# A change to a kernel

A Trainium2 kernel in raw Bass. Each change is traced through the code before it is run; then its result is given, and at the end why.

## The inputs

The reference program's inputs, by name, type and shape:

~~~text
x: float32 [6250, 256]
src: int32 [200000]
dst: int32 [200000]
edge_attr_96: float32 [200000, 96]
L0_gnn_u: float32 [8, 64]
L0_gnn_W1: float32 [608, 1024]
L0_gnn_b1: float32 [1024]
L0_gnn_W2: float32 [1024, 256]
L0_gnn_b2: float32 [256]
L0_mix_W_qkv: float32 [256, 768]
L0_mix_b_qkv: float32 [768]
L0_mix_W_out: float32 [256, 256]
L0_mix_b_out: float32 [256]
L0_ffn_attention_mask: float32 [8, 1, 1, 512]
L0_ffn_wr: float32 [256, 1]
L0_ffn_br: float32 [1]
L0_ffn_w1: float32 [256, 1024]
L0_ffn_b1: float32 [1024]
L0_ffn_w2: float32 [1024, 256]
L0_ffn_b2: float32 [256]
~~~

## The kernel

This version passes the check below. Parts that the changes do not touch are left out, as marked.

~~~python
import numpy as np
import concourse.bass as bass
from concourse import mybir
from concourse.alu_op_type import AluOpType as ALU
from contextlib import ExitStack
ACT = mybir.ActivationFunctionType
f32 = mybir.dt.float32
i32 = mybir.dt.int32
f32r = mybir.dt.float32r
FMAX = float(np.finfo(np.float32).max)
P = 128
NODES, NF = 6250, 256
EDGES, EF = 200000, 96
HID = 1024
GF = 64
TILES = -(-NODES // P)
GT = 4
GROUPS = TILES // GT
LAST = NODES - (TILES - 1) * P
# ... lines 20 to 27 left out
SEL = NODES // 2 - 1
STILES = -(-SEL // P)
SGROUPS = STILES // GT
SLAST = SEL - (STILES - 1) * P
TAIL = 3 * EF - 2 * P
AW = 2 * P + 3 * TAIL
# ... lines 34 to 36 left out
BATCH = 7
EPS = 1e-5
KF = NF // P
DIG = 15
DTOP = 7
ROUNDS = 7
LB = 512
LBLOCKS = -(-STILES * P // LB)
LT = LB // P
KH = HID // P
YROW = NF + 8
TR = 3 * TAIL + 2
# ... lines 49 to 60 left out
def build(nc, x, dstp, edges, u, W1, b1, W2, b2, Wqkv, bqkv, Wout, bout, wr, br, w1, fb1, w2, fb2, out):
    dram = lambda n, s, d=f32: nc.dram_tensor(n, s, d).ap()
    xT_d = dram("xT_d", (GROUPS + 1, P, KF, GT * P))
# ... lines 64 to 66 left out
    base_d = dram("base_d", (NODES, NF))
    att_d = dram("att_d", (NODES, NF))
    yrow_d = dram("yrow_d", (NODES, YROW))
    keep = ExitStack()
    with keep:
        ksb = lambda n, s, d=f32: keep.enter_context(nc.sbuf_tensor(n, s, d))
# ... lines 73 to 79 left out
        idx = ksb("idx", [P, 3, TILES], i32)
        iHead, iTail, iScan = (idx[:, i, :] for i in range(3))
        ic = [ksb(f"ic{i}", [P, 3, GT], i32) for i in range(2)]
# ... lines 83 to 87 left out
        wgt = ksb("wgt", [P, TILES])
# ... lines 89 to 91 left out
        s_out = keep.enter_context(nc.semaphore("d_out"))
# ... lines 93 to 99 left out
        with ExitStack() as ctx:
# ... lines 101 to 172 left out
            wrb = sb("wrb", [P, NF + 1])
            tailT = sb("tailT", [TR, GT * P], f32r)
# ... lines 175 to 307 left out
            s_fs = sem("s_fs")
# ... lines 309 to 313 left out
            s_t2 = sem("s_t2")
# ... lines 315 to 407 left out
            psA, psH, psO = psT, psQ + psKx, [psR, psC]
            psN, psP, psL, psI = psT[0], psT[1], [psR, psC], psKx[1]
            psY, psG, psF = psT, psQ + psKx, [psR, psC]
# ... lines 411 to 419 left out
            def gather_raw(e, nt, rows, done):
                for t in range(nt):
                    for i, to in enumerate((graw[e][0:rows, t, 0:4, :], graw[e][0:rows, t, 4:8, :])):
                        nc.gpsimd.indirect_dma_start(
# ... lines 424 to 432 stand in the diff
                    engine.wait_ge(s_g0[t], 16)
                elif t == 0:
                    engine.wait_ge(s_g[g % 2], 16 * GT * ((g - 1) // 2) + 16 * chosen(g)[0])
# ... lines 436 to 439 left out
            def gather_scan(e, nt, rows, done):
                for t in range(nt):
                    nc.gpsimd.indirect_dma_start(
                        out=grow[e][0:rows, t, :], out_offset=None, in_=scan_d,
                        in_offset=bass.IndirectOffsetOnAxis(ap=ic[e][0:rows, 2, t:t + 1], axis=0)).then_inc(done, 16)
            bs = dcur[:, 0:GT * NF].bitcast(f32).rearrange("p (t f) -> p t f", t=GT)
# ... lines 446 to 457 stand in the diff
            block = ctx.enter_context(nc.Block())
            @block.sync
            def _(sp):
# ... lines 461 to 491 left out
                for c in range(36, CHUNKS):
# ... lines 493 to 501 left out
                    elif c == 42:
                        for i in range(3):
                            sp.dma_start(rW1t[i * TAIL:(i + 1) * TAIL, :], W1[4 * P:4 * P + TAIL, :]).then_inc(s_wl[5], 16)
                        sp.dma_start(ub[0:GF, :], W1[NF + 3 * EF:NF + 3 * EF + GF, :]).then_inc(s_wl[5], 16)
# ... lines 506 to 533 stand in the diff
                    with sp.Fori(1, 5) as h:
                        for e in range(2):
                            turn(h * 2 + e, e)
# ... lines 537 to 547 left out
            def _(pool):
                nc.gpsimd.memset(ident[:, :], 0.0).then_inc(s_id, 1)
                pool.wait_ge(s_id, 1)
                nc.gpsimd.affine_select(out=ident[:, :], in_=ident[:, :], compare_op=ALU.not_equal, fill=1.0, base=0,
                                        pattern=[[-1, P]], channel_multiplier=1).then_inc(s_const, 1)
# ... lines 553 to 589 left out
                nc.gpsimd.indirect_dma_start(out=fix[:, :], out_offset=None, in_=scan_d,
                                             in_offset=bass.IndirectOffsetOnAxis(ap=fixi[:, 0:1], axis=0)).then_inc(s_fix, 16)
# ... lines 592 to 616 stand in the diff
                    add_attention(0, 0, 32)
                    add_attention(1, 1, 32)
                    gather(3, 1)
                    add_attention(2, 0, 64)
                    with pool.Fori(2, 6) as h:
                        gather(h * 2, 0)
                        add_attention(h * 2 - 1, 1, h * 32)
                        gather(h * 2 + 1, 1)
# ... lines 625 to 649 stand in the diff
                        gather(g)
                    for g in range(SGROUPS + 1):
                        scatter(g)
                        if g + 2 <= SGROUPS:
                            gather(g + 2)
                    pool.wait_ge(s_out, 16 * STILES)
                last_network()
            @block.vector
            def _(dve):
# ... lines 659 to 876 left out
                def repair():
# ... lines 878 to 880 left out
# ... lines 881 to 889 stand in the diff
                        each = lambda s_: s_[r, cols].rearrange("p (t o) -> p t o", o=1)
                        if part == 0:
                            if isinstance(g, int) and g == 0:
# ... lines 893 to 914 left out
# ... lines 915 to 921 stand in the diff
# ... lines 922 to 925 left out
                            nc.vector.tensor_tensor(agg[r, ts, 2 * EF:3 * EF], asum, each(rcnt).broadcast_to([rows, nt, EF]), ALU.mult).then_inc(s_as, 1)
                            for i in range(2):
                                lo = 3 * EF + i * TAIL
# ... lines 929 to 965 stand in the diff
# ... lines 966 to 971 left out
# ... lines 972 to 978 stand in the diff
# ... lines 979 to 984 left out
# ... lines 985 to 1008 stand in the diff
# ... lines 1009 to 1012 left out
# ... lines 1013 to 1018 stand in the diff
                        aggregates_low(0, t)
                    def turn(g, e, h):
                        nxt = not isinstance(g, int) or g < GROUPS
                        for m in range(KH):
                            relu_low(g, m)
                            if m < 5 and nxt:
# ... lines 1025 to 1041 stand in the diff
                        variances(g)
                    for g in range(2):
                        turn(g, g, 0)
                    with dve.Fori(1, 5) as h:
                        for e in range(2):
# ... lines 1047 to 1056 stand in the diff
                    ins.then_inc(s_cv, 1)
                    dve.wait_ge(s_cv, nc_[0])
                def selection_constants():
                    dve.wait_ge(s_iota, 4)
                    cstep(nc.vector.tensor_copy(num[:, :], numi[:, :]))
                    cstep(nc.vector.tensor_scalar(dtop[:, :], num[:, 0:DTOP], float(1 << 28), None, ALU.mult))
                    for i in range(ROUNDS):
                        cstep(nc.vector.tensor_scalar(digs[:, i, :], num[:, :], float(1 << (24 - 4 * i)), None, ALU.mult))
                    cstep(nc.vector.tensor_scalar(offs[:, :], num[:, 0:LBLOCKS], -float(LB), float(LB), ALU.mult, ALU.add))
                    cstep(nc.vector.tensor_copy(cand[:, 0:DTOP], dtop[:, :]))
                    cstep(nc.vector.tensor_scalar(valid[:, :], node[:, :], float(NODES), None, ALU.is_lt))
                    cstep(nc.vector.tensor_scalar(outside[:, :], valid[:, :], 1.0, None, ALU.subtract))
                    cstep(nc.vector.memset(cnt[:, :], 0.0))
                    cstep(nc.vector.memset(within[:, :, :], 1.0))
                    cstep(nc.vector.memset(within[:, 1, 0:1], 0.0))
                    cstep(nc.vector.memset(rank[:, 0:1], 0.0))
                    cstep(nc.vector.memset(rows_[:, P:P + 1], float(P)))
                    cstep(nc.vector.memset(rows_[0:1, P:P + 1], 0.0))
                    cstep(nc.vector.tensor_copy(tri_b[:, :], tri[:, :]))
                    cstep(nc.vector.tensor_copy(ones_b[:, :], ones[:, :]))
                node_stage()
                def selection():
# ... lines 1079 to 1127 left out
                    cstep(nc.vector.tensor_scalar(cumT[:, :], offs[0:TILES, :], psP[0:TILES, 3 * P:3 * P + 1], None, ALU.add))
# ... lines 1129 to 1138 stand in the diff
                        nc.vector.tensor_scalar(step_[:, b * LB:(b + 1) * LB], rf[0:TILES, :], cumT[:, b:b + 1], None, ALU.is_ge).then_inc(s_step, 1)
                    def ranked(b):
# ... lines 1141 to 1143 left out
                        nc.vector.scalar_tensor_tensor(below[b % 2][:, :], psL[b % 2][:, :], -float(b * LB), rf[:, :], ALU.add, ALU.is_le).then_inc(s_cmp, 1)
# ... lines 1145 to 1159 left out
                def last_network():
                    dve.wait_ge(s_fl, 9)
                    for g in range(SGROUPS + 1):
                        nt, rows = chosen(g)
                        n = slice(0, nt * rows)
                        for m in range(KH):
# ... lines 1166 to 1187 stand in the diff
                            nc.vector.scalar_tensor_tensor(res, psF[k % 2][0:rows, NF:2 * NF], gate, res, ALU.mult, ALU.add).then_inc(s_z, 1)
                            dve.wait_ge(s_z, written(g, t) - 1)
                            nc.vector.scalar_tensor_tensor(zo[0:rows, t, :], psF[k % 2][0:rows, 0:NF], gate, res, ALU.mult, ALU.add).then_inc(s_z, 1)
                            if t + 2 < after:
# ... lines 1192 to 1196 left out
            def _(act):
# ... lines 1198 to 1314 left out
                def turn(g):
                    nt, rows = shape(g)
                    after = shape(g + 1)[0] if g < GROUPS else 0
                    for t in range(GT):
                        if g >= 2:
                            keys(g - 2, t)
                        if t < nt:
                            squares(g, t)
                            base_rows(g, t)
                        if t + 2 < nt:
                            node_columns(g, t + 2)
                        for i in MIDDLE.get((g, t), ()):
                            middle(i)
                        for i in FINE.get((g, t), ()):
                            fine(i)
                    if g + 2 <= GROUPS:
                        nt2, rows2 = shape(g + 2)
                        act.dma_start(xg[g % 2][0:rows2, 0:nt2, :], x_group(g + 2, nt2, rows2)).then_inc(s_xg[g % 2], 16)
                    if g >= 1:
                        act.wait_ge(s_qTo, g * 16)
                    for t in range(GT):
                        if t < after:
                            normalise(g + 1, t)
                        if t < nt:
                            act.wait_ge(s_trq, g * GT + t + 1)
                            nc.scalar.copy(qT[:, :, t * P:t * P + rows],
                                           psT[(nt + t) % 2][:, 0:2 * P].rearrange("p (c n) -> p c n", c=KF)[:, :, 0:rows]).then_inc(s_evq, 1)
                    for t in range(min(after, 2)):
                        node_columns(g + 1, t)
                    act.wait_ge(s_evq, g * GT + nt)
                    act.dma_start(qT_d[bass.ds(g, 1), :, :, 0:nt * rows].rearrange("o p c n -> p (o c) n"), qT[:, :, 0:nt * rows]).then_inc(s_qTo, 16)
# ... lines 1346 to 1428 left out
                for e in range(2):
                    act.dma_start(xTr[e][:, :, :], xT_d[e:e + 1, :, :, :].rearrange("o p c n -> p (o c) n")).then_inc(s_ld[e], 16)
                    for to, src in ((bg[e], base_d), (tg[e], att_d)):
                        act.dma_start(to[:, :, :], src[e * GT * P:(e + 1) * GT * P, :].rearrange("(t p) f -> p t f", p=P)).then_inc(s_lb[e], 16)
                weights(GROUPS)
                def node_stage():
# ... lines 1435 to 1477 stand in the diff
                    nc.scalar.copy(xTs[0][:, :, :], xTr[0][:, :, :]).then_inc(s_xh, 1)
                    high_parts(0, 0, 0)
                    for g in range(2):
                        turn(g, g, 0)
                    with act.Fori(1, 5) as h:
                        for e in range(2):
                            turn(h * 2 + e, e, h)
# ... lines 1485 to 1491 stand in the diff
                    act.wait_ge(s_fw[0], 16)
                    nc.scalar.copy(F1[0][:, :, :], rF1[:, :, :]).then_inc(s_fh, 1)
                    act.wait_ge(s_fw[1], 48)
                    nc.scalar.copy(F2w[:, :, 0, :], rF2[:, :, :]).then_inc(s_fh, 1)
                    act.wait_ge(s_iota, 2)
                    nc.scalar.copy(rf[:, :], ri[:, :]).then_inc(s_fh, 1)
# ... lines 1498 to 1502 left out
                    nc.scalar.copy(f2b[:, :], psC[:, 0:NF]).then_inc(s_fl, 1)
                    nc.scalar.activation(gf[0][:, 0:1], ones[:, 0:1], ACT.Gelu_apprx_tanh)
                def last_network():
                    def y_high(g):
                        nt, rows = chosen(g)
# ... lines 1508 to 1516 stand in the diff
                        n = nt * rows
                        for m in range(KH):
# ... lines 1519 to 1522 left out
                            nc.scalar.activation(gf[m % 4][:, 0:n], psG[m % 4][:, 0:n], ACT.Gelu_apprx_tanh, bias=f1c[:, m:m + 1]).then_inc(s_ge, 1)
# ... lines 1524 to 1530 stand in the diff
                        if g < SGROUPS:
# ... lines 1532 to 1535 left out
            def _(pe):
# ... lines 1537 to 1613 left out
                def turn(g):
                    nt, rows = shape(g)
                    after = shape(g + 1)[0] if g < GROUPS else 0
                    for t in range(nt):
                        queries_and_keys(g, t)
                        base(g, t)
                        if t + 2 < nt:
                            transpose_nodes(g, t + 2)
                    for step_, t in (("k", 0), ("q", 0), ("q", 1), ("k", 1), ("q", 2), ("q", 3), ("k", 2), ("x", 0), ("x", 1), ("k", 3)):
                        if step_ == "k" and g >= 2:
                            key_products(g - 2, t)
                        elif step_ == "q" and t < nt:
                            transpose_queries(g, t)
                        elif step_ == "x" and t < after:
                            transpose_nodes(g + 1, t)
# ... lines 1629 to 1723 left out
                    tail_part(i)
# ... lines 1725 to 1755 stand in the diff
                    def hidden(g, begun=0):
                        pe.wait_ge(s_xl, g + 1)
                        for m in range(KH):
                            if m >= begun:
# ... lines 1760 to 1769 stand in the diff
                            ins = split_wide(nc, o, [h_[:, m, cols] for h_ in hT], W2w[:, m, :, :], m == 0, m == KH - 1)
# ... lines 1771 to 1779 stand in the diff
                    pe.wait_ge(s_wlo, LOWS + 4)
                    pe.wait_ge(s_xl, 1)
                    for m in range(4):
                        hidden_nodes(0, m)
                    pe.wait_ge(s_fixo, 2)
                    transposes(0, range(GT))
                    turn(0, 4)
                    with pe.Fori(1, 11) as g:
                        turn(g)
                    turn(11)
                    turn(12)
                node_stage()
                def selection():
                    def low_product(i):
                        hi, _, raw = low_piece(i)
# ... lines 1795 to 1825 left out
                def last_network():
                    def transposes(g, tiles):
# ... lines 1828 to 1844 stand in the diff
# ... lines 1845 to 1858 left out
                    for g in range(SGROUPS + 1):
                        nt, rows = chosen(g)
                        for m in range(2 if g == 0 else 0, KH):
                            hidden(g, m)
                        after = chosen(g + 1)[0] if g < SGROUPS else 0
# ... lines 1864 to 1870 stand in the diff
# ... lines 1871 to 1874 left out
                            ins.then_inc(s_f, 1)
# ... lines 1876 to 1901 left out
~~~

## The check

Each version is built for the chip and then run in the instruction-level simulator with its race detector on. The run must end, and the outputs must be finite and agree with the reference within bounds. A version can fail by a data race, a semaphore race, a deadlock, NaN or inf, wrong values, a read of memory that it has not written, or a refusal by the build. The simulator fills memory that was never written with NaN and refuses most reads of bytes that still belong to an earlier tile.

## Change 1, to the kernel above

~~~diff
--- before.py
+++ after.py
@@ -424,9 +424,10 @@
                             out=to.rearrange("p i f -> p (i f)"), out_offset=None, in_=raw_v,
                             in_offset=bass.IndirectOffsetOnAxis(ap=ic[e][0:rows, i, t:t + 1], axis=0)).then_inc(done, 16)
             def gather_chosen(g, t, done):
+                k = place(g) + t
                 nc.gpsimd.indirect_dma_start(
-                    out=yg[g % 2][0:chosen(g)[1], t, :], out_offset=None, in_=yrow_d,
-                    in_offset=bass.IndirectOffsetOnAxis(ap=lst[0:chosen(g)[1], g * GT + t:g * GT + t + 1], axis=0)).then_inc(done, 16)
+                    out=yg[g % 2][0:rows_at(k), t, :], out_offset=None, in_=yrow_d,
+                    in_offset=bass.IndirectOffsetOnAxis(ap=lst[0:rows_at(k), k:k + 1], axis=0)).then_inc(done, 16)
             FIRST = {2: (0,), 3: (1,), 4: (2,), 5: (3,)}
             def wait_chosen(engine, g, t):
                 if g == 0:
@@ -446,12 +447,22 @@
             qT1 = dprv[:, 0:KF * GT * P].bitcast(f32).rearrange("p (c n) -> p c n", c=KF)
             sq = (qT, qT1, xT, kc[:, 0:KF, :])
             stage = (bs, k2[0], xn[0][:, :, 0:NF], xn[1][:, :, 0:NF])
+            def part_of(g):
+                return (2, P) if isinstance(g, int) and g == GROUPS else (3, P) if isinstance(g, int) and g == GROUPS - 1 else (GT, P)
+            def begin(g):
+                return TILES - 2 if isinstance(g, int) and g == GROUPS else g * GT
+            def odd(g, t):
+                return (t + (TILES - 2 if isinstance(g, int) and g == GROUPS else 0)) % 2
             def shape(g):
                 return (1, LAST) if isinstance(g, int) and g == GROUPS else (GT, P)
             def chosen(g):
-                return (1, SLAST) if g == SGROUPS else (GT, P)
+                return (2, P) if g == SGROUPS else (3, P) if g == SGROUPS - 1 else (GT, P)
+            def place(g):
+                return STILES - 2 if g == SGROUPS else g * GT
+            def rows_at(k):
+                return SLAST if k == STILES - 1 else P
             def written(g, t):
-                return g * (3 * GT) + chosen(g)[0] + 2 * (t + 1)
+                return place(g) * 3 + chosen(g)[0] + 2 * (t + 1)
             def x_group(g, nt, rows):
                 return x[bass.ds(g * GT * P, nt * rows), :].rearrange("(t p) f -> p t f", p=rows)
             xs = [xn[0][:, :, 0:NF], xn[1][:, :, 0:NF], q2, k2[0]]
@@ -506,28 +517,36 @@
                         sp.dma_start(ub[GF:GF + 1, :], b1.rearrange("(a b) -> a b", a=1)).then_inc(s_wl[5], 16)
                 def node_stage():
                     def load(g, e):
-                        nt, rows = shape(g)
+                        nt, rows = part_of(g)
                         n = nt * rows
+                        if isinstance(g, int) and g == GROUPS:
+                            for t, (o, lo, n) in enumerate(((GROUPS - 1, (GT - 1) * P, P), (GROUPS, 0, LAST))):
+                                r0 = (begin(g) + t) * P
+                                sp.dma_start(xTr[e][:, :, t * P:t * P + n], xT_d[o:o + 1, :, :, lo:lo + n].rearrange("o p c n -> p (o c) n")).then_inc(s_ld[e], 16)
+                                sp.dma_start(bg[e][0:n, t, :], base_d[r0:r0 + n, :]).then_inc(s_lb[e], 16)
+                                sp.dma_start(tg[e][0:n, t, :], att_d[r0:r0 + n, :]).then_inc(s_lb[e], 16)
+                            return
                         sp.dma_start(xTr[e][:, :, 0:n], xT_d[bass.ds(g, 1), :, :, 0:n].rearrange("o p c n -> p (o c) n")).then_inc(s_ld[e], 16)
                         sp.dma_start(bg[e][0:rows, 0:nt, :],
                                      base_d[bass.ds(g * GT * P, n), :].rearrange("(t p) f -> p t f", p=rows)).then_inc(s_lb[e], 16)
                         sp.dma_start(tg[e][0:rows, 0:nt, :],
                                      att_d[bass.ds(g * GT * P, n), :].rearrange("(t p) f -> p t f", p=rows)).then_inc(s_lb[e], 16)
                     def store(g):
-                        nt, rows = shape(g)
+                        nt, _ = part_of(g)
                         for t in range(nt):
-                            r0 = bass.ds(g * GT * P + t * P, rows)
-                            sp.wait_ge(s_res, g * GT + t + 1)
+                            rows = LAST if isinstance(g, int) and g == GROUPS and t == 1 else P
+                            r0 = bass.ds(begin(g) * P + t * P, rows)
+                            sp.wait_ge(s_res, begin(g) + t + 1)
                             sp.dma_start(out[r0, :], xres[0:rows, t, :]).then_inc(s_st, 16)
-                            sp.wait_ge(s_fin, g * (GT * NFIN) + t * NFIN + NFIN)
+                            sp.wait_ge(s_fin, begin(g) * NFIN + t * NFIN + NFIN)
                             sp.dma_start(yrow_d[r0, :], yr[0:rows, t, :]).then_inc(s_st, 16)
                     def turn(g, e):
-                        nt, rows = shape(g)
+                        nt, rows = part_of(g)
                         if not isinstance(g, int) or g >= 1:
                             store(g - 1)
                         if not isinstance(g, int) or g + 2 <= GROUPS:
                             sp.wait_ge(s_xl, g + 1)
-                            sp.wait_ge(s_x2, g * (2 * GT) + 2 * nt)
+                            sp.wait_ge(s_x2, begin(g) * 2 + 2 * nt)
                             load(g + 2, e)
                     for g in range(2):
                         turn(g, g)
@@ -592,25 +611,33 @@
                 pool.wait_ge(s_fixo, 2)
                 nc.gpsimd.indirect_dma_start(out=scan_d, out_offset=bass.IndirectOffsetOnAxis(ap=fixi[:, 0:1], axis=0),
                                              in_=fix[:, :], in_offset=None).then_inc(s_fixs, 16)
+                pool.wait_ge(s_t2, TILES)
+                pool.wait_ge(s_fs, TILES)
+                nc.gpsimd.iota(numi[:, :], pattern=[[1, DIG]], base=1, channel_multiplier=0).then_inc(s_iota, 1)
+                nc.gpsimd.iota(ri[:, :], pattern=[[1, LB]], base=0, channel_multiplier=0).then_inc(s_iota, 1)
+                nc.gpsimd.memset(tri[:, :], 1.0).then_inc(s_iota, 1)
+                pool.wait_ge(s_iota, 3)
+                nc.gpsimd.affine_select(out=tri[:, :], in_=tri[:, :], compare_op=ALU.is_gt, fill=0.0, base=0,
+                                        pattern=[[1, P]], channel_multiplier=-1).then_inc(s_iota, 1)
                 pool.wait_ge(s_fixs, 16)
                 gather_scan(0, GT, P, s_g0s)
                 early(1, s_ga[1])
                 gather_scan(1, GT, P, s_ga[1])
                 def node_stage():
                     def gather(g, e):
-                        nt, rows = shape(g)
+                        nt, rows = part_of(g)
                         if not isinstance(g, int) or g >= 2:
                             pool.wait_ge(s_am, g * NAM - NAM)
                             pool.wait_ge(s_as, g * NAS - NAS)
                         if not isinstance(g, int) or g >= 3:
                             pool.wait_ge(s_o, g * GT - 2 * GT)
-                        nc.gpsimd.tensor_copy(ic[e][0:rows, :, 0:nt], idx[0:rows, :, bass.ds(g * GT, nt)]).then_inc(s_ic, 1)
+                        nc.gpsimd.tensor_copy(ic[e][0:rows, :, 0:nt], idx[0:rows, :, bass.ds(begin(g), nt)]).then_inc(s_ic, 1)
                         pool.wait_ge(s_ic, g * 2 - 1)
                         pool.sem_inc(s_ic, 1)
                         gather_raw(e, nt, rows, s_ga[e])
                         gather_scan(e, nt, rows, s_ga[e])
                     def add_attention(g, e, n):
-                        nt, rows = shape(g)
+                        nt, rows = part_of(g)
                         pool.wait_ge(s_lb[e], n)
                         nc.gpsimd.tensor_tensor(bg[e][0:rows, 0:nt, :], bg[e][0:rows, 0:nt, :], tg[e][0:rows, 0:nt, :], ALU.add).then_inc(s_bsum, 1)
                     gather(2, 0)
@@ -625,25 +652,20 @@
                         add_attention(h * 2, 0, h * 32 + 32)
                     gather(GROUPS, 0)
                     add_attention(GROUPS - 1, 1, 6 * 32)
-                    add_attention(GROUPS, 0, 7 * 32)
+                    add_attention(GROUPS, 0, 6 * 32 + 64)
                 node_stage()
-                nc.gpsimd.iota(numi[:, :], pattern=[[1, DIG]], base=1, channel_multiplier=0).then_inc(s_iota, 1)
-                nc.gpsimd.iota(ri[:, :], pattern=[[1, LB]], base=0, channel_multiplier=0).then_inc(s_iota, 1)
-                nc.gpsimd.memset(tri[:, :], 1.0).then_inc(s_iota, 1)
-                pool.wait_ge(s_iota, 3)
-                nc.gpsimd.affine_select(out=tri[:, :], in_=tri[:, :], compare_op=ALU.is_gt, fill=0.0, base=0,
-                                        pattern=[[1, P]], channel_multiplier=-1).then_inc(s_iota, 1)
                 def last_network():
                     def gather(g):
                         pool.wait_ge(s_lst, g + 1)
                         for t in range(chosen(g)[0]):
                             gather_chosen(g, t, s_g0[t] if g == 0 else s_g[g % 2])
                     def scatter(g):
-                        nt, rows = chosen(g)
-                        for t in range(nt):
+                        for t in range(chosen(g)[0]):
+                            k = place(g) + t
+                            rows = rows_at(k)
                             pool.wait_ge(s_z, written(g, t))
                             nc.gpsimd.indirect_dma_start(
-                                out=out, out_offset=bass.IndirectOffsetOnAxis(ap=lst[0:rows, g * GT + t:g * GT + t + 1], axis=0),
+                                out=out, out_offset=bass.IndirectOffsetOnAxis(ap=lst[0:rows, k:k + 1], axis=0),
                                 in_=zo[0:rows, t, :], in_offset=None).then_inc(s_out, 16)
                     pool.wait_ge(s_st, 32 * TILES)
                     for g in range(2):
@@ -881,9 +903,9 @@
                     nc.vector.tensor_tensor(fix[:, EF:AGG], fix[:, EF:AGG], psR[:, P:P + EF], ALU.add).then_inc(s_fixo, 1)
                 def node_stage():
                     def aggregate(g, e, h, part):
-                        nt, rows = shape(g)
+                        nt, rows = part_of(g)
                         r, ts = slice(0, rows), slice(0, nt)
-                        cols = bass.ds(g * GT, nt)
+                        cols = bass.ds(begin(g), nt)
                         am0, as0 = g * NAM, g * NAS
                         raw = graw[e][r, ts, 1:7, :]
                         msel, ksel = (s_[r, cols, :].rearrange("p t (i o) -> p t i o", o=1).broadcast_to([rows, nt, 6, EF]) for s_ in (mSel, kSel))
@@ -915,7 +937,7 @@
                         else:
                             am, asum = agg[r, ts, EF:2 * EF], agg[r, ts, 0:EF]
                             if not isinstance(g, int) or g >= 1:
-                                dve.wait_ge(s_A, g * GT)
+                                dve.wait_ge(s_A, begin(g))
                             dve.wait_ge(s_am, am0 + 4)
                             nc.vector.tensor_tensor(am, kept[r, ts, 0, :], kept[r, ts, 1, :], ALU.max).then_inc(s_am, 1)
                             dve.wait_ge(s_as, as0 + 4)
@@ -929,37 +951,37 @@
                                 nc.vector.tensor_tensor(agg[r, ts, lo:lo + TAIL], agg[r, ts, EF - TAIL:EF],
                                                         each(rcnt).broadcast_to([rows, nt, TAIL]), ALU.mult).then_inc(s_as, 1)
                     def aggregates_low(g, t):
-                        nt, rows = shape(g)
-                        dve.wait_ge(s_ah, g * (2 * GT) + 2 * t + 2)
+                        nt, rows = part_of(g)
+                        dve.wait_ge(s_ah, begin(g) * 2 + 2 * t + 2)
                         cols, r = slice(t * P, t * P + rows), slice(2 * TAIL, 3 * TAIL)
                         nc.vector.tensor_tensor(aggT[1][:, :, cols],
-                                                psA[t % 2][:, 0:2 * P].rearrange("p (c n) -> p c n", c=2)[:, :, 0:rows],
+                                                psA[odd(g, t)][:, 0:2 * P].rearrange("p (c n) -> p c n", c=2)[:, :, 0:rows],
                                                 aggT[0][:, :, cols].bitcast(f32), ALU.subtract).then_inc(s_al, 1)
-                        nc.vector.tensor_tensor(tailT[r, cols], psA[t % 2][r, 2 * P:2 * P + rows], tailT[r, cols].bitcast(f32),
+                        nc.vector.tensor_tensor(tailT[r, cols], psA[odd(g, t)][r, 2 * P:2 * P + rows], tailT[r, cols].bitcast(f32),
                                                 ALU.subtract).then_inc(s_al, 1)
                     def nodes_low(g, e):
-                        nt, rows = shape(g)
+                        nt, rows = part_of(g)
                         dve.wait_ge(s_xh, g + 1)
                         n = slice(0, nt * rows)
                         nc.vector.tensor_tensor(xTs[1][:, :, n], xTr[e][:, :, n], xTs[0][:, :, n].bitcast(f32), ALU.subtract).then_inc(s_xl, 1)
                     def relu_low(g, m):
-                        nt, rows = shape(g)
+                        nt, rows = part_of(g)
                         n = slice(0, nt * rows)
                         dve.wait_ge(s_rh, g * KH + m + 1)
                         nc.vector.scalar_tensor_tensor(hT[1][:, m, n], psH[m % 4][:, n], 0.0, hT[0][:, m, n].bitcast(f32),
                                                        ALU.max, ALU.subtract).then_inc(s_rl, 1)
                     def add_up(g, e, t):
-                        nt, rows = shape(g)
-                        k = g * GT + t
+                        nt, rows = part_of(g)
+                        k = begin(g) + t
                         dve.wait_ge(s_o, k + 1)
-                        nc.vector.tensor_tensor(x2[0:rows, t, :], bg[e][0:rows, t, :], psO[t % 2][0:rows, NF:2 * NF], ALU.add).then_inc(s_x2, 1)
+                        nc.vector.tensor_tensor(x2[0:rows, t, :], bg[e][0:rows, t, :], psO[odd(g, t)][0:rows, NF:2 * NF], ALU.add).then_inc(s_x2, 1)
                         dve.wait_ge(s_x2, k * 2 + 1)
-                        nc.vector.tensor_tensor(x2[0:rows, t, :], x2[0:rows, t, :], psO[t % 2][0:rows, 0:NF], ALU.add).then_inc(s_x2, 1)
+                        nc.vector.tensor_tensor(x2[0:rows, t, :], x2[0:rows, t, :], psO[odd(g, t)][0:rows, 0:NF], ALU.add).then_inc(s_x2, 1)
                         dve.wait_ge(s_x2, k * 2 + 2)
                         nc.vector.bn_stats(st2[0:rows, t, :], x2[0:rows, t, :]).then_inc(s_ln2, 1)
                     def variances(g):
-                        nt, rows = shape(g)
-                        dve.wait_ge(s_ln2, g * GT + nt)
+                        nt, rows = part_of(g)
+                        dve.wait_ge(s_ln2, begin(g) + nt)
                         r, n = slice(0, rows), slice(0, nt)
                         nc.vector.tensor_tensor(mean2[r, n], st2[r, n, 1], st2[r, n, 4], ALU.add).then_inc(s_va, 1)
                         nc.vector.tensor_tensor(t1[r, n], st2[r, n, 1], st2[r, n, 4], ALU.subtract).then_inc(s_va, 1)
@@ -972,7 +994,7 @@
                         dve.wait_ge(s_va, g * NVA + 6)
                         nc.vector.tensor_scalar(va2[r, n], va2[r, n], EPS, None, ALU.add).then_inc(s_va, 1)
                     def deviation(g):
-                        nt, rows = shape(g)
+                        nt, rows = part_of(g)
                         dve.wait_ge(s_sq2, g + 1)
                         r, n = slice(0, rows), slice(0, nt)
                         nc.vector.reciprocal(t1[r, n], sd2[r, n]).then_inc(s_va, 1)
@@ -985,24 +1007,24 @@
                         dve.wait_ge(s_va, g * NVA + 11)
                         nc.vector.reciprocal(rs2[r, n], t1[r, n]).then_inc(s_va, 1)
                         if not isinstance(g, int) or g >= 1:
-                            dve.wait_ge(s_st, g * (32 * GT))
+                            dve.wait_ge(s_st, begin(g) * 32)
                         nc.vector.tensor_scalar(yr[r, n, NF + 1], t1[r, n], 1.0, None, ALU.add).then_inc(s_va, 1)
                         nc.vector.tensor_copy(yr[r, n, NF + 2], mean2[r, n]).then_inc(s_va, 1)
                         dve.wait_ge(s_va, g * NVA + 12)
                         nc.vector.scalar_tensor_tensor(nm2[r, n], mean2[r, n], -1.0, rs2[r, n], ALU.mult, ALU.mult).then_inc(s_va, 1)
                         nc.vector.tensor_scalar(rs2p[r, n], rs2[r, n], 1.0, None, ALU.add).then_inc(s_va, 1)
                     def finish(g, t):
-                        nt, rows = shape(g)
+                        nt, rows = part_of(g)
                         r = slice(0, rows)
-                        k0 = g * (GT * NFIN) + t * NFIN
-                        dve.wait_ge(s_y, g * GT + t + 1)
+                        k0 = begin(g) * NFIN + t * NFIN
+                        dve.wait_ge(s_y, begin(g) + t + 1)
                         nc.vector.scalar_tensor_tensor(prod[r, :], yr[r, t, 0:NF], 1.0, wrb[r, 0:NF], ALU.mult, ALU.mult,
                                                        accum_out=wst[r, t:t + 1]).then_inc(s_fin, 1)
                         dve.wait_ge(s_fin, k0 + 1)
                         nc.vector.tensor_scalar(yr[r, t, NF:NF + 1], wst[r, t:t + 1], wrb[r, NF:NF + 1],
                                                 None, ALU.add).then_inc(s_fin, 1)
                         if t == nt - 1:
-                            ins = nc.vector.tensor_scalar(wgt[r, bass.ds(g * GT, nt)], wst[r, 0:nt], wrb[r, NF:NF + 1], None, ALU.add)
+                            ins = nc.vector.tensor_scalar(wgt[r, bass.ds(begin(g), nt)], wst[r, 0:nt], wrb[r, NF:NF + 1], None, ALU.add)
                             if isinstance(g, int) and g == GROUPS:
                                 ins.then_inc(s_cv, 1)
                     aggregate(0, 0, 0, 0)
@@ -1013,6 +1035,7 @@
                     dve.wait_ge(s_wlo, LOWS + 4)
                     nc.vector.memset(yr[:, :, NF:YROW], 0.0).then_inc(s_u, 1)
                     dve.wait_ge(s_u, 1)
+                    selection_constants()
                     for part in range(3, 5):
                         aggregate(0, 0, 0, part)
                     for t in range(GT):
@@ -1025,17 +1048,17 @@
                                 aggregate(g + 1, 1 - e, h + e, m)
                             if m == GT - 2 and (not isinstance(g, int) or g >= 1):
                                 deviation(g - 1)
-                            if m >= GT and (not isinstance(g, int) or g >= 1):
+                            if m >= GT and (not isinstance(g, int) or g >= 1) and m - GT < part_of(g - 1)[0]:
                                 finish(g - 1, m - GT)
-                        after = shape(g + 1)[0] if nxt else 0
+                        after = part_of(g + 1)[0] if nxt else 0
                         for t in range(min(after, 2)):
                             aggregates_low(g + 1, t)
                         if nxt:
                             nodes_low(g + 1, 1 - e)
                         dve.wait_ge(s_bsum, g + 1)
                         if not isinstance(g, int) or g >= 1:
-                            dve.wait_ge(s_res, g * GT)
-                        for t in range(shape(g)[0]):
+                            dve.wait_ge(s_res, begin(g))
+                        for t in range(part_of(g)[0]):
                             add_up(g, e, t)
                             if t + 2 < after:
                                 aggregates_low(g + 1, t + 2)
@@ -1047,10 +1070,10 @@
                             turn(h * 2 + e, e, h)
                     for g in range(10, 12):
                         turn(g, g % 2, g // 2)
-                    selection_constants()
                     turn(GROUPS, 0, GROUPS // 2)
                     deviation(GROUPS)
-                    finish(GROUPS, 0)
+                    for t in range(2):
+                        finish(GROUPS, t)
                 nc_ = [0]
                 def cstep(ins):
                     nc_[0] += 1
@@ -1129,10 +1152,10 @@
                     cstep(nc.vector.tensor_copy(rows_[:, 0:P], psP[0:TILES, 2 * P:3 * P]))
                 def y_low(g, t):
                     nt, rows = chosen(g)
-                    dve.wait_ge(s_yh, g * GT + t + 1)
+                    dve.wait_ge(s_yh, place(g) + t + 1)
                     cols = slice(t * P, t * P + rows)
                     nc.vector.tensor_tensor(yT[1][:, :, cols],
-                                            psY[t % 2][:, 0:2 * P].rearrange("p (c n) -> p c n", c=KF)[:, :, 0:rows],
+                                            psY[(place(g) + t) % 2][:, 0:2 * P].rearrange("p (c n) -> p c n", c=KF)[:, :, 0:rows],
                                             yT[0][:, :, cols].bitcast(f32), ALU.subtract).then_inc(s_yl, 1)
                 def rows_of_list():
                     def reached(b):
@@ -1166,22 +1189,22 @@
                             k = g * KH + m
                             dve.wait_ge(s_ge, k + 1)
                             if g:
-                                dve.wait_ge(s_f, g * GT)
+                                dve.wait_ge(s_f, place(g))
                             nc.vector.tensor_copy(gT[0][:, m, n], gf[m % 4][:, n]).then_inc(s_gh, 1)
                             dve.wait_ge(s_gh, k + 1)
                             nc.vector.tensor_tensor(gT[1][:, m, n], gf[m % 4][:, n], gT[0][:, m, n].bitcast(f32), ALU.subtract).then_inc(s_gl, 1)
                             if 4 <= m < 4 + nt:
                                 t = m - 4
-                                dve.wait_ge(s_xr, g * GT + t + 1)
+                                dve.wait_ge(s_xr, place(g) + t + 1)
                                 nc.vector.scalar_tensor_tensor(xsel[0:rows, t, :], f2b[0:rows, :], yg[g % 2][0:rows, t, NF:NF + 1], xsel[0:rows, t, :],
                                                                ALU.mult, ALU.add).then_inc(s_z, 1)
                         after = chosen(g + 1)[0] if g < SGROUPS else 0
                         for t in range(min(after, 2)):
                             y_low(g + 1, t)
                         if g:
-                            dve.wait_ge(s_out, 16 * g * GT)
+                            dve.wait_ge(s_out, 16 * place(g))
                         for t in range(nt):
-                            k = g * GT + t
+                            k = place(g) + t
                             dve.wait_ge(s_f, k + 1)
                             dve.wait_ge(s_z, written(g, t) - 2)
                             gate, res = yg[g % 2][0:rows, t, NF:NF + 1], xsel[0:rows, t, :]
@@ -1435,43 +1458,43 @@
                     nc.scalar.copy(tailT[3 * TAIL:3 * TAIL + 2, :].rearrange("o (t p) -> o t p", p=P),
                                    ones[3 * TAIL:3 * TAIL + 2, :].rearrange("o (t p) -> o t p", t=1).broadcast_to([2, GT, P])).then_inc(s_one, 1)
                     def high_parts(g, e, h):
-                        nt, rows = shape(g)
+                        nt, rows = part_of(g)
                         if not isinstance(g, int) or g >= 1:
                             act.wait_ge(s_h, g * KH)
                         for t in range(nt):
-                            act.wait_ge(s_A, g * GT + t + 1)
+                            act.wait_ge(s_A, begin(g) + t + 1)
                             nc.scalar.copy(aggT[0][:, :, t * P:t * P + rows],
-                                           psA[t % 2][:, 0:2 * P].rearrange("p (c n) -> p c n", c=2)[:, :, 0:rows]).then_inc(s_ah, 1)
-                            nc.scalar.copy(tailT[0:3 * TAIL, t * P:t * P + rows], psA[t % 2][0:3 * TAIL, 2 * P:2 * P + rows]).then_inc(s_ah, 1)
+                                           psA[odd(g, t)][:, 0:2 * P].rearrange("p (c n) -> p c n", c=2)[:, :, 0:rows]).then_inc(s_ah, 1)
+                            nc.scalar.copy(tailT[0:3 * TAIL, t * P:t * P + rows], psA[odd(g, t)][0:3 * TAIL, 2 * P:2 * P + rows]).then_inc(s_ah, 1)
                             if t == min(nt, 2) - 1 and not (isinstance(g, int) and g == 0):
-                                act.wait_ge(s_ld[e], h * 16 + 16)
+                                act.wait_ge(s_ld[e], h * 16 + (32 if isinstance(g, int) and g == GROUPS else 16))
                                 n = slice(0, nt * rows)
                                 nc.scalar.copy(xTs[0][:, :, n], xTr[e][:, :, n]).then_inc(s_xh, 1)
                     def turn(g, e, h):
-                        nt, rows = shape(g)
+                        nt, rows = part_of(g)
                         n = nt * rows
                         for m in range(KH):
                             act.wait_ge(s_h, g * KH + m + 1)
                             if not isinstance(g, int) or g >= 1:
-                                act.wait_ge(s_o, g * GT)
+                                act.wait_ge(s_o, begin(g))
                             nc.scalar.activation(hT[0][:, m, 0:n], psH[m % 4][:, 0:n], ACT.Relu).then_inc(s_rh, 1)
                             if m == 1 and (not isinstance(g, int) or g >= 1):
                                 root(g - 1)
-                            if m >= GT and (not isinstance(g, int) or g >= 1):
+                            if m >= GT and (not isinstance(g, int) or g >= 1) and m - GT < part_of(g - 1)[0]:
                                 norm_rows(g - 1, m - GT)
                         if not isinstance(g, int) or g < GROUPS:
                             high_parts(g + 1, 1 - e, h + e)
                     def root(g):
-                        nt, rows = shape(g)
+                        nt, rows = part_of(g)
                         act.wait_ge(s_va, g * NVA + 7)
                         nc.scalar.sqrt(sd2[0:rows, 0:nt], va2[0:rows, 0:nt]).then_inc(s_sq2, 1)
                     def norm_rows(g, t):
-                        nt, rows = shape(g)
+                        nt, rows = part_of(g)
                         r = slice(0, rows)
                         if t == 0:
                             act.wait_ge(s_va, g * NVA + NVA)
                             if not isinstance(g, int) or g >= 1:
-                                act.wait_ge(s_st, g * (32 * GT))
+                                act.wait_ge(s_st, begin(g) * 32)
                         nc.scalar.activation(yr[r, t, 0:NF], x2[r, t, :], ACT.Identity, bias=nm2[r, t:t + 1], scale=rs2[r, t:t + 1]).then_inc(s_y, 1)
                         nc.scalar.activation(xres[r, t, :], x2[r, t, :], ACT.Identity, bias=nm2[r, t:t + 1], scale=rs2p[r, t:t + 1]).then_inc(s_res, 1)
                     act.wait_ge(s_ld[0], 16)
@@ -1485,7 +1508,8 @@
                     for g in range(10, 13):
                         turn(g, g % 2, g // 2)
                     root(GROUPS)
-                    norm_rows(GROUPS, 0)
+                    for t in range(2):
+                        norm_rows(GROUPS, t)
                 node_stage()
                 def last_weights():
                     act.wait_ge(s_o, TILES)
@@ -1508,9 +1532,9 @@
                         if g:
                             act.wait_ge(s_u1, g * KH)
                         for t in range(nt):
-                            act.wait_ge(s_yt, g * GT + t + 1)
+                            act.wait_ge(s_yt, place(g) + t + 1)
                             nc.scalar.copy(yT[0][:, :, t * P:t * P + rows],
-                                           psY[t % 2][:, 0:2 * P].rearrange("p (c n) -> p c n", c=KF)[:, :, 0:rows]).then_inc(s_yh, 1)
+                                           psY[(place(g) + t) % 2][:, 0:2 * P].rearrange("p (c n) -> p c n", c=KF)[:, :, 0:rows]).then_inc(s_yh, 1)
                     y_high(0)
                     for g in range(SGROUPS + 1):
                         nt, rows = chosen(g)
@@ -1524,7 +1548,7 @@
                             if m < nt:
                                 wait_chosen(act, g, m)
                                 if m == 0 and g:
-                                    act.wait_ge(s_z, written(g - 1, GT - 1))
+                                    act.wait_ge(s_z, written(g - 1, chosen(g - 1)[0] - 1))
                                 y = yg[g % 2]
                                 nc.scalar.activation(xsel[0:rows, m, :], y[0:rows, m, 0:NF], ACT.Identity, bias=y[0:rows, m, NF + 2:NF + 3],
                                                      scale=y[0:rows, m, NF + 1:NF + 2]).then_inc(s_xr, 1)
@@ -1725,31 +1749,31 @@
                 def node_stage():
                     pe.wait_ge(s_one, 1)
                     def transposes(g, tiles):
-                        nt, rows = shape(g)
+                        nt, rows = part_of(g)
                         for t in tiles:
                             if t == 0:
                                 pe.wait_ge(s_am, g * NAM + NAM)
                                 pe.wait_ge(s_as, g * NAS + NAS)
                             if not isinstance(g, int) or g * GT + t >= 2:
-                                pe.wait_ge(s_al, g * (2 * GT) + 2 * t - 2)
+                                pe.wait_ge(s_al, begin(g) * 2 + 2 * t - 2)
                             for i in range(3):
                                 f = min(P, AW - i * P)
-                                ins = nc.tensor.transpose(psA[t % 2][0:f, i * P:i * P + rows], agg[0:rows, t, i * P:i * P + f],
+                                ins = nc.tensor.transpose(psA[odd(g, t)][0:f, i * P:i * P + rows], agg[0:rows, t, i * P:i * P + f],
                                                           ident[0:rows, 0:rows])
                             ins.then_inc(s_A, 1)
                     def hidden_nodes(g, m):
-                        nt, rows = shape(g)
+                        nt, rows = part_of(g)
                         n = slice(0, nt * rows)
                         if not isinstance(g, int) or g * KH + m >= 4:
                             pe.wait_ge(s_rl, g * KH + m - 3)
                         for c in range(KF):
                             split3(nc, psH[m % 4][:, n], [w[:, c, m * P:(m + 1) * P] for w in W1f], [x_[:, c, n] for x_ in xTs], c == 0, False)
                     def hidden_edges(g, m):
-                        nt, rows = shape(g)
+                        nt, rows = part_of(g)
                         n = slice(0, nt * rows)
                         o, w_ = psH[m % 4][:, n], slice(m * P, (m + 1) * P)
                         if m == 0:
-                            pe.wait_ge(s_al, g * (2 * GT) + 2 * nt)
+                            pe.wait_ge(s_al, begin(g) * 2 + 2 * nt)
                         for c in range(2):
                             split3(nc, o, [w[:, 2 + c, w_] for w in W1f], [a[:, c, n] for a in aggT], False, False)
                         nc.tensor.matmul(o, W1t[:, w_], tailT[:, n], start=False, stop=True).then_inc(s_h, 1)
@@ -1760,10 +1784,10 @@
                                 hidden_nodes(g, m)
                             hidden_edges(g, m)
                     def output(g, t):
-                        nt, rows = shape(g)
+                        nt, rows = part_of(g)
                         if not isinstance(g, int) or g * GT + t >= 2:
-                            pe.wait_ge(s_x2, g * (2 * GT) + 2 * t - 2)
-                        o, cols = psO[t % 2][0:rows, :], slice(t * P, t * P + rows)
+                            pe.wait_ge(s_x2, begin(g) * 2 + 2 * t - 2)
+                        o, cols = psO[odd(g, t)][0:rows, :], slice(t * P, t * P + rows)
                         for m in range(KH):
                             if t == 0:
                                 pe.wait_ge(s_rl, g * KH + m + 1)
@@ -1771,9 +1795,9 @@
                         ins.then_inc(s_o, 1)
                     def turn(g, begun=0):
                         hidden(g, begun)
-                        after = shape(g + 1)[0] if not isinstance(g, int) or g < GROUPS else 0
+                        after = part_of(g + 1)[0] if not isinstance(g, int) or g < GROUPS else 0
                         transposes(g + 1, range(min(after, 2)))
-                        for t in range(shape(g)[0]):
+                        for t in range(part_of(g)[0]):
                             output(g, t)
                             if t + 2 < after:
                                 transposes(g + 1, [t + 2])
@@ -1828,17 +1852,17 @@
                         nt, rows = chosen(g)
                         for t in tiles:
                             wait_chosen(pe, g, t)
-                            if g * GT + t >= 2:
-                                pe.wait_ge(s_yl, g * GT + t - 1)
+                            if place(g) + t >= 2:
+                                pe.wait_ge(s_yl, place(g) + t - 1)
                             for c in range(KF):
-                                ins = nc.tensor.transpose(psY[t % 2][:, c * P:c * P + rows], yg[g % 2][0:rows, t, c * P:(c + 1) * P],
+                                ins = nc.tensor.transpose(psY[(place(g) + t) % 2][:, c * P:c * P + rows], yg[g % 2][0:rows, t, c * P:(c + 1) * P],
                                                           ident[0:rows, 0:rows])
                             ins.then_inc(s_yt, 1)
                     def hidden(g, m):
                         nt, rows = chosen(g)
                         n = slice(0, nt * rows)
                         if m == 0:
-                            pe.wait_ge(s_yl, g * GT + nt)
+                            pe.wait_ge(s_yl, place(g) + nt)
                         if g * KH + m >= 4:
                             pe.wait_ge(s_ge, g * KH + m - 3)
                         if g == 0 and m == 3:
@@ -1864,7 +1888,7 @@
                         if after:
                             transposes(g + 1, range(min(after, 2)))
                         for t in range(nt):
-                            k = g * GT + t
+                            k = place(g) + t
                             if k >= 2:
                                 pe.wait_ge(s_z, written((k - 2) // GT, (k - 2) % GT))
                             o, cols = psF[k % 2][0:rows, :], slice(t * P, t * P + rows)
~~~

### Trace

Step 1. The hunks in order.
- `gather_chosen`: tile number `k = place(g) + t`, rows from `rows_at(k)`; touches `yg`, `lst`.
- New helpers `part_of`, `begin`, `odd`, `place`, `rows_at`; `chosen` and `written` change.
- SP: `load`, `store`, `turn`; touches `xTr`, `bg`, `tg`, s_ld, s_lb, s_st.
- Pool: iotas and `tri` move ahead of node_stage, behind s_t2 and s_fs; `gather` and `add_attention` take `part_of`; the scatter is renumbered.
- DVE: aggregate, aggregates_low, add_up, finish and the rest take `part_of`/`begin`/`odd`; `selection_constants()` moves early; y_low and last_network are renumbered.
- ACT: high_parts, turn, norm_rows, y_high are renumbered.
- PE: transposes, hidden, output and turn are renumbered, on psA, psO, psY, s_A, s_al, s_x2.

Step 2. Sizes. NODES 6250 gives TILES = 49, GROUPS = 12, LAST = 106. Group 11 becomes tiles 44, 45, 46 and group 12 becomes tiles 47, 48. SEL = 3124 gives STILES = 25, SLAST = 52, SGROUPS = 6. Chosen group 5 is tiles 20 to 22 and group 6 is 23 and 24, with place(6) = 23.

Step 3. SP load of group 12. The two `xT_d` pieces are group 11 columns 384:512 and group 12 columns 0:106. They add 32 to s_ld[0] after six loads of 16, total 128. ACT waits `h * 16 + 32` with h = 6, also 128. s_lb[0] gets 192 + 64, and the pool waits `6 * 32 + 64`. Columns 106:128 of tile 1 in `xTr`, and its rows 106:128 in `bg`, keep group 10's values, which were written. Both counts agree.

Step 4. SP store. store(12) waits s_res at 48 and 49, and stores LAST rows at 6144. The s_st total is 32 * 49, as the pool expects. DVE and ACT wait 47 * 32 = 1504 before overwriting yr and xres for group 12, which covers tiles 0 to 46. This is consistent.

Step 5. `part_of(g)` returns 3 or 2 tiles only for a Python int; a loop register gives GT = 4. Which engine meets group 11 through a register?
- DVE: `dve.Fori(1, 5)` covers g = 2..9, then `range(10, 12)`. turn(10) is int, so g + 1 = 11 is int and has 3 tiles.
- ACT: Fori(1, 5), then `range(10, 13)`; high_parts(11) is int and has 3 tiles.
- SP: in the last trip g = 9 calls load(11) through a register. It loads four tiles, 512 columns, all inside `xT_d` and `base_d`. That is only surplus data, with the same increments.
- Pool: `pool.Fori(2, 6)` covers h = 2..5, and `gather(h * 2 + 1, 1)` with h = 5 is group 11 through a register.
- PE: `with pe.Fori(1, 11) as g: turn(g)` covers g = 1..10. Its last trip reaches group 11 as g + 1 through a register.
The last two need following.

Step 6. Pool, group 11. gather_raw issues 8 gathers and gather_scan 4, so s_ga[1] rises by 192. DVE aggregate(11) has nt = 3. If its wait counts by nt it asks for 144 of 192, which a mixture of the twelve DMAs could meet. The wait is in lines 893-914, left out, so this remains a possible semaphore race and no more.

Step 7. PE, g = 10 in the loop. `after = part_of(g + 1)[0]` is 4, since g is a register. transposes(11, [0, 1]) brings s_A to 46. output(10, 0) is followed by transposes(11, [2]), s_A = 47. output(10, 1) is followed by `if t + 2 < after`, 3 < 4, so transposes(11, [3]) runs too. It waits s_al at 44 * 2 + 6 - 2 = 92. DVE turn(10) issues aggregates_low(11, 0) and (11, 1) before its add_up loop, giving 92, so this does not hang. The extra transpose reads `agg[:, 3, :]`, left from group 10, writes psA[1], and raises s_A to 48.

Step 8. Does anything absorb the extra increment? The tiles before group 12 number 47, and every consumer counts them so. ACT high_parts(12) with t = 0 waits `begin(12) + 0 + 1` = 48. That value is reached by the stray transpose, before tile 47 is transposed. Its other wait, `act.wait_ge(s_h, g * KH)` = 96, is met by the last hidden_edges of group 11. After that hidden, PE turn(11) calls transposes(12, range(2)). Tile 47 goes to psA[odd(12, 0)] = psA[(0 + 47) % 2] = psA[1]. Its s_al wait is 47 * 2 - 2 = 92, already met, since it expects only tile 45's reads to be over.

Step 9. So after s_h = 96 PE writes psA[1] with the transposes for tile 47, while ACT reads the same psA[1] in `nc.scalar.copy(aggT[0]...psA[odd(g, t)]...)`. PE's waits on s_am and s_as are for group 12 aggregates and do not wait for this ACT read. ACT waits for nothing that follows the tile 47 transpose. The Trainium skill's PSUM page says a TensorE write and a ScalarE read of one bank and quadrant at once raise a collision. Even when they miss each other in time, the pair is unordered.

Step 10. The next tile shifts as well. ACT waits 49 for tile 48, which the tile 47 transpose supplies, and then reads psA[0] against PE's tile 48 transpose. Without a detector aggT would hold group 10's leftovers, so values would be wrong too. No deadlock follows, because s_A is only too large.

Step 11. Remaining places.
- psO: tile 47 uses psO[1], waits s_x2 at 92, two tiles back. Good.
- Chosen stage: `written((k - 2) // GT, (k - 2) % GT)` for k = 24 is written(5, 2) = 60 + 3 + 6 = 69. Group 5 starts at 60 with 3 first increments and 2 per tile, so it closes. s_g for group 6 is 128 + 32, matching two gathers.
- zo and xsel rows 52:128 of tile 24 rest on yg leftovers of group 4, which were written.
- idx, mSel and rcnt rows 106:128 of column 48 are written in left-out lines.
- Early `selection_constants()`: s_iota reaches 4 before Pool's node_stage, so DVE does not stall for ever. Whether tri_b or digs share bytes with live buffers is left out.

Step 12. Weighing. The stray fourth transpose of group 11 is certain on every schedule, and it lets ACT read psA[1] unordered with PE's tile 47 write. Ahead of it in time stands only the possible partial count on s_ga[1], whose wait is not printed. The forecast is a data race on psA, with a semaphore race as the nearest alternative.

Verdict before the run: it fails with a data race (chance of passing: 4 in 100).

### Result

The version failed with a semaphore race.

~~~text
SemaphoreRace: DVE (I-4754) waits for semaphore $199 b_ga1 >= 1104, which can be met by Pool (I-1341) (incremented it to 976), Pool (I-1344) (incremented it to 992), Pool (I-1347) (incremented it to 1008), Pool (I-1350) (incremented it to 1024), Pool (I-1353) (incremented it to 1040), Pool (I-1356) (incremented it to 1056), Pool (I-1359) (incremented it to 1072), Pool (I-1362) (incremented it to 1088), Pool (I-1365) (incremented it to 1104) and also by Pool (I-1350) (incremented it to 1024), Pool (I-1353) (incremented it to 1040), Pool (I-1356) (incremented it to 1056), Pool (I-1359) (incremented it to 1072), Pool (I-1362) (incremented it to 1088), Pool (I-1365) (incremented it to 1104), Pool (I-1368) (incremented it to 1120), Pool (I-1371) (incremented it to 1136), Pool (I-1374) (incremented it to 1152): on hardware the wait may pass after either.
~~~

## Trying a fix

Step 6 found it: s_ga[1] is b_ga1. Five earlier groups give 960; DVE asks 960 + 144 = 1104, while Pool's register loop reaches 1152. Group 11 must issue three tiles, so its iteration needs integers. PE's register slip from step 7 needs the same, with turn(10) unrolled.

~~~diff
--- before.py
+++ after.py
@@ -646,9 +646,13 @@
                     gather(3, 1)
                     add_attention(2, 0, 64)
-                    with pool.Fori(2, 6) as h:
+                    with pool.Fori(2, 5) as h:
                         gather(h * 2, 0)
                         add_attention(h * 2 - 1, 1, h * 32)
                         gather(h * 2 + 1, 1)
                         add_attention(h * 2, 0, h * 32 + 32)
+                    gather(10, 0)
+                    add_attention(9, 1, 5 * 32)
+                    gather(11, 1)
+                    add_attention(10, 0, 6 * 32)
                     gather(GROUPS, 0)
                     add_attention(GROUPS - 1, 1, 6 * 32)
@@ -1809,6 +1813,7 @@
                     transposes(0, range(GT))
                     turn(0, 4)
-                    with pe.Fori(1, 11) as g:
+                    with pe.Fori(1, 10) as g:
                         turn(g)
+                    turn(10)
                     turn(11)
                     turn(12)
~~~

Pool now issues nine gathers for group 11, so b_ga1 ends at 1104 and the wait counts them all. PE transposes three tiles, so s_A stands at 47 before tile 47. The unrolled calls keep the order and the other thresholds. The remaining risk lies in left-out lines: rows 106 to 127 of tile 48, a fixed count by GT, or storage shared with the early constants. Chance of passing: 66 in 100.

The patched version passed the check.

The run confirms the two hunks together: no race, deadlock or wrong value is left in the simulator; the patched version was not run on a chip. It cures the fault and keeps the 3 and 2 tile split; one trip of each loop is unrolled. The PE hunk was not tested alone, so the psA fault is not proven by a run. SP still loads group 11 by register with four tiles, which is surplus only.

## Why change 1 failed

The rule that decides: where a wait counts DMA increments, the increments that it does not count must be ordered after the wait, or after the increments that it counts. The surplus gathers of group 11 were ordered after neither. Even the first nine in issue order are eight raw gathers and one scan gather, so the scan data of tiles 1 and 2 would be uncovered.

Before the change `shape` gave group 11 four tiles for a register and for an int alike, so both sides counted twelve.

A chip would likely be harmed too: the Trainium skill's DMA page says the DMA engines finish independently, so DVE could read gathers that have not landed (not run).

The trace in hindsight. Step 6 had the cause and the right numbers, "144 of 192", but left it as "a possible semaphore race and no more", and step 12 ranked the psA fault above it. Printed code pointed to the answer. In the passing kernel `gather(GROUPS, 0)` uses `shape`, one tile, and so adds only 48; a wait fixed at 192 per group could never pass there, so DVE's wait, though not printed, very likely counts by nt. Group 11's wait also belongs to DVE's turn(10), before tile 47 is transposed, so it is met first.

The counts and the missing order in steps 7 to 10 hold on a recount. Step 10 is too firm about the values: what ACT copies into `aggT` depends on timing, and for tile 48 an early read would find tile 46 of group 11 in psA[0], not group 10. The failing run stopped before it could show that fault, so it is likely but not shown by a run. The patched version does not have it: with `turn(10)` outside `pe.Fori`, g + 1 is the int 11.

To carry over. When a helper picks a shape by `isinstance(g, int)`, list for each engine whether the changed group is reached through a loop register or a Python int, including through g + 1, and compare the increments issued with the count waited for.
